# A change to a kernel

A Trainium2 kernel in raw Bass. Each change is traced through the code before it is run; then its result is given, and at the end why.

## The inputs

From the reference program:

~~~python
kernel_name = 'mk_gnn_ffn_d1_gnn_r32_b0df48'
~~~

The reference program's inputs, by name, type and shape:

~~~text
x: float32 [3125, 256]
src: int32 [50000]
dst: int32 [50000]
L0_gnn_W1: float32 [512, 512]
L0_gnn_b1: float32 [512]
L0_gnn_W2: float32 [512, 256]
L0_gnn_b2: float32 [256]
L0_ffn_gamma: float32 [256]
L0_ffn_beta: float32 [256]
L0_ffn_Wr: float32 [256, 8]
L0_ffn_br: float32 [8]
L0_ffn_W1: float32 [8, 256, 512]
L0_ffn_b1: float32 [8, 512]
L0_ffn_W2: float32 [8, 512, 256]
L0_ffn_b2: float32 [8, 256]
~~~

## The kernel

This version passes the check below. Parts that the changes do not touch are left out, as marked.

~~~python
from contextlib import ExitStack
import concourse.bass as bass
from concourse import mybir
F32 = mybir.dt.float32
F32R = mybir.dt.float32r
I32 = mybir.dt.int32
BF16 = mybir.dt.bfloat16
U16 = mybir.dt.uint16
ALU = mybir.AluOpType
ACT = mybir.ActivationFunctionType
AX = mybir.AxisListType
P = 128
EPS = 1e-5
DEG_EPS = 1e-8
UNROLL = 16
RING = 16
CREDIT = 16
GROUP = 4
TAGS = 4
AWAKE = (32, 32, 14, 6)
# ... lines 21 to 27 stand in the diff
EXPAND_AHEAD, SEED_AHEAD, HI_AHEAD, TILES_AHEAD = 3, 7, 5, 6
# ... lines 29 to 35 stand in the diff
    return n + 3
def freed(n):
    return n + 1
def after(n):
    return n + CREDIT + 1
def build(nc, x, src, dst, g_w1, g_b1, g_w2, g_b2, gamma, beta, wr, br, f_w1, f_b1, f_w2, f_b2, out):
    N, D = x.shape
    E = src.shape[0]
    H = g_w1.shape[1]
    NEXP = wr.shape[1]
    NT = ceil_div(N, P)
    TAIL = N - (NT - 1) * P
    EB = ceil_div(E, P)
    NS = ceil_div(EB + ceil_div(2 * NT, 3), GROUP) * GROUP
    NS_ALL = ceil_div(max(NS, EB), UNROLL) * UNROLL
    SC = ceil_div(NS_ALL + 1, P)
    ER = next(r for r in range(P, 0, -1) if E % r == 0)
    EC = E // ER
    NG = NS // GROUP
    MS = (2 * N + NEXP * (P - 1)) // P
# ... lines 56 to 62 stand in the diff
        return row(v).to_broadcast([P, n])
    q_rows = nc.dram_tensor("q_rows", (NT * P, H), F32, kind="Internal").ap()
    src_blocks = nc.dram_tensor("src_blocks", (EB + 1, P), I32, kind="Internal").ap()
    dst_blocks = nc.dram_tensor("dst_blocks", (EB + 1, P), I32, kind="Internal").ap()
    tile_of_slot = nc.dram_tensor("tile_of_slot", (SC, P), U16, kind="Internal").ap()
    rel_blocks = nc.dram_tensor("rel_blocks", (SC * P, P), BF16, kind="Internal").ap()
    xm_rows = nc.dram_tensor("xm_rows", (NT * P, D + TAGS), F32, kind="Internal").ap()
    ctx = ExitStack()
    with ctx:
        def sb(name, shape, dt=F32, stack=ctx):
            return stack.enter_context(nc.sbuf_tensor(name, shape, dt))
        def sem(name):
            return ctx.enter_context(nc.semaphore(name))
        bank = [ctx.enter_context(nc.psum_tensor(f"bank{i}", [P, 512], F32)) for i in range(3)]
        agg_ps = ctx.enter_context(nc.psum_tensor("agg_ps", [P, 2, 512], F32))
        deg_ps = ctx.enter_context(nc.psum_tensor("deg_ps", [P, 2, 512], F32))
        bank7 = ctx.enter_context(nc.psum_tensor("bank7", [P, 512], F32))
        def whole(name, shape, dt=F32, stack=ctx):
            return sb(name, shape, dt, stack)[tuple(slice(None) for _ in shape)]
# ... lines 82 to 84 left out
        before = sb("before", [P, P])
# ... lines 86 to 98 left out
        x_all = sb("x_all", [P, NT, D])
        w_wide = sb("w_wide", [P, KH * (D + NEXP)])
        w2g = w_wide[:].rearrange("p (k d) -> p k d", k=KH)
        w1d = w_wide[:, 0:KD * (H + NEXP)].rearrange("p (k h) -> p k h", k=KD)
        gain_rows = sb("gain_rows", [P, KD, 3, NEXP])
        gain_sum = sb("gain_sum", [P, 3, NEXP])
        rows_sb = sb("rows_sb", [P, 3, D])
# ... lines 106 to 111 left out
        p_hi = sb("p_hi", [P, NT, H], F32R, high_ctx)
        high_ctx.close()
        agg_all = sb("agg_all", [P, NT, H])
# ... lines 115 to 126 left out
        p_lo = sb("p_lo", [P, NT, H], F32R, edge_ctx)
        a_ctx = ExitStack()
        w1g = sb("w1g", [P, 2 * KD, H], F32, a_ctx)
        b1g = sb("b1g", [P, H], F32, a_ctx)
        xn_buf = sb("xn_buf", [P, 3, D], F32, a_ctx)
        q_buf = sb("q_buf", [P, Q_RING, H], F32, a_ctx)
        first_ok = whole("first_ok", [P, 32], F32, a_ctx)
# ... lines 134 to 171 left out
        gath = sb("gath", [P, RING, H], F32, b_ctx)
        h_hi = sb("h_hi", [P, HI_RING, H], F32R, b_ctx)
        h_lo = sb("h_lo", [P, LO_RING, H], F32R, b_ctx)
# ... lines 175 to 191 left out
        fw1 = sb("fw1", [P, NEXP, KD, H])
        fw2 = sb("fw2", [P, NEXP, KH, D])
        b1T = sb("b1T", [P, NEXP * KH])
        turn_i = sb("turn_i", [P, 2, MS], U16)
        b2f = sb("b2f", [P, NEXP, D])
# ... lines 197 to 211 left out
        aggT = sb("aggT", [P, 2, H], F32, c_ctx)
        bias_in = sb("bias_in", [P, 2, D], F32, c_ctx)
        xt = sb("xt", [P, XT_RING, D], F32, c_ctx)
# ... lines 215 to 224 left out
        tok = spare_part(tok_at, 6 * (D + TAGS)).rearrange("p (b d) -> p b d", b=6)
# ... lines 226 to 257 left out
        actT = sb("actT", [P, 2, H], F32, d_ctx)
        fw1_now = sb("fw1_now", [P, 2, KD, H], F32, d_ctx)
        tokT = sb("tokT", [P, 2, D], F32, d_ctx)
        y_out = sb("y_out", [P, 5, D], F32, d_ctx)
# ... lines 262 to 313 left out
        with nc.Block(no_gpsimd_drain=True) as block:
# ... lines 315 to 351 left out
                            load_rel(sp, q)
            @block.gpsimd
            def _(pool):
                pool.memset(zero_r[:].bitcast(F32), 0.0).then_inc(s_bc, 1)
                pool.memset(ones_mat[:], 1.0).then_inc(s_const, 1)
                pool.memset(eps_col[:], EPS).then_inc(s_const, 1)
                pool.memset(eps2_col[:], EPS * EPS).then_inc(s_const, 1)
                pool.wait_ge(s_const, 3)
                pool.affine_select(out=ident[:], in_=ones_mat[:], compare_op=ALU.is_equal, fill=0.0, base=0,
                                   pattern=[[-1, P]], channel_multiplier=1).then_inc(s_const, 1)
                pool.iota(limit[:, :], pattern=[[P, NT]], base=P, channel_multiplier=0,
                          allow_small_or_imprecise_dtypes=True).then_inc(s_const, 1)
                pool.iota(row_limit[:, :], pattern=[[0, 1]], base=P, channel_multiplier=P,
                          allow_small_or_imprecise_dtypes=True).then_inc(s_const, 1)
                pool.iota(iota_row[:], pattern=[[1, P]], base=0, channel_multiplier=0,
                          allow_small_or_imprecise_dtypes=True).then_inc(s_const, 1)
                pool.iota(slot_no[:], pattern=[[P, SC]], base=0, channel_multiplier=1,
                          allow_small_or_imprecise_dtypes=True).then_inc(s_const, 1)
                pool.iota(valid[:], pattern=[[P, NT]], base=0, channel_multiplier=1,
                          allow_small_or_imprecise_dtypes=True).then_inc(s_const, 1)
                pool.affine_select(out=before[:], in_=ones_mat[:], compare_op=ALU.is_gt, fill=0.0, base=0,
                                   pattern=[[1, P]], channel_multiplier=-1).then_inc(s_const, 1)
                pool.iota(first_ok[:, :], pattern=[[PARTS * HALF_PERIOD, 32]], base=FIRST_RING - (READY - 1) * PARTS * HALF_PERIOD, channel_multiplier=0,
                          allow_small_or_imprecise_dtypes=True).then_inc(s_const, 1)
                for k in range(2):
                    pool.memset(pad_i[0:1, k, :], -k).then_inc(s_const, 1)
                pool.memset(tile_hot[:].bitcast(F32), 0.0).then_inc(s_bc, 1)
                pool.wait_ge(s_bc, 2)
                pool.memset(tile_hot[:, NT:NT + 1].bitcast(F32), 1.0).then_inc(s_bc, 1)
                pool.memset(group_hot[:].bitcast(F32), 0.0).then_inc(s_bc, 1)
                pool.iota(down_nt[:], pattern=[[-1, NT + 1]], base=NT, channel_multiplier=0,
                          allow_small_or_imprecise_dtypes=True).then_inc(s_bc, 1)
                pool.wait_ge(s_bc, 5)
                pool.memset(group_hot[:, NG:NG + 1].bitcast(F32), 1.0).then_inc(s_bc, 1)
                pool.wait_ge(s_index, 1)
                pool.indirect_dma_start(out=edge_i[0:NT, :], out_offset=None, in_=dst_lines,
                                        in_offset=bass.IndirectOffsetOnAxis(ap=row_i[0:NT, :], axis=0)).then_inc(s_edge, 16)
                pool.wait_ge(s_dst, 16)
                pool.wait_ge(s_dst_next, 32)
                for k in range(2):
                    pool.tensor_copy(dense[0:ER, k, :], dense_i[0:ER, k, :]).then_inc(s_cast, 1)
                pool.wait_ge(s_cast, 2)
                pool.tensor_tensor(descent[0:ER, :], dense[0:ER, 0, :], dense[0:ER, 1, :], ALU.subtract).then_inc(s_cast, 1)
                pool.wait_ge(s_edge, 16)
# ... lines 396 to 406 left out
            def _(dve):
# ... lines 408 to 453 left out
                def count_in_rows():
# ... lines 455 to 464 left out
                    dve.sem_inc(s_cnt, 1)
                base = []
# ... lines 467 to 489 left out
                def add_slots():
# ... lines 491 to 498 left out
                    base.append(a_)
                def find_tiles():
                    then(dve.scalar_tensor_tensor(out=shift[:, 0:NT], in0=base[0][:, 0:NT], scalar=float(-P), in1=start_f[:, 0:NT],
                                                  op0=ALU.mult, op1=ALU.add))
                    then(dve.tensor_scalar(too_soon[:, NT:NT + 1], base[0][:, NT:NT + 1], float(NS), None, ALU.is_gt))
                    then(dve.tensor_tensor(too_soon[:, 0:NT], first_ok[:, 0:NT], base[0][:, 0:NT], ALU.is_gt))
                    now()
                    then(dve.tensor_reduce(soonest[:, :], too_soon[:, READY:NT + 1], AX.X, ALU.max))
                    then(dve.tensor_tensor(dshift[:, 0:NT - 1], shift[:, 1:NT], shift[:, 0:NT - 1], ALU.subtract))
                    then(dve.tensor_tensor(msk[:, :, :], base[0][:, 1:NT].unsqueeze(1).to_broadcast([P, SC, NT - 1]),
# ... lines 509 to 517 left out
                def find_blocks():
# ... lines 519 to 532 left out
                    dve.sem_inc(s_index, 1)
# ... lines 534 to 538 left out
                def first_table():
# ... lines 540 to 552 left out
                    dve.sem_inc(s_table, 1)
                def take_difference():
                    for k in range(2):
                        dve.wait_ge(s_w[k], 16)
                    dve.tensor_tensor(w1d[:, :, 0:H], w1g[:, 0:KD, :], w1g[:, KD:2 * KD, :], ALU.subtract).then_inc(s_wdiff, 1)
# ... lines 558 to 597 left out
            def _(actv):
                w1 = g_w1.rearrange("(k p) h -> p k h", p=P)
                actv.dma_start(w1g[:, KD:2 * KD, :], w1[:, KD:2 * KD, :]).then_inc(s_w[1], 16)
                actv.dma_start(b1g[:], bcast(g_b1, H)).then_inc(s_b1, 16)
# ... lines 602 to 605 left out
                def turn(t):
                    actv.wait_ge(s_xnT_ps, t + 1)
                    actv.activation(x_all[:, t, :], (bank7 if t % 2 else bank[2])[:, 0:D], ACT.Copy).then_inc(s_xnT, 1)
                def normalise(t):
                    k = next(k for k, (t0, n) in enumerate(parts) if t0 <= t < t0 + n)
# ... lines 611 to 624 left out
                for t in range(NT):
# ... lines 626 to 632 left out
                    if t == SUMS_AT + 7:
                        actv.wait_ge(s_const, 4)
                        actv.activation(ident_r[:], ident[:], ACT.Copy)
                    if t == SPREAD_AT + 2:
                        actv.wait_ge(s_table, 1)
                        actv.activation(rel_b, rel_rows, ACT.Copy).then_inc(s_relb, 1)
# ... lines 639 to 641 left out
                        actv.activation(rel_t[:], deg_ps[:, 0, :], ACT.Copy)
# ... lines 643 to 698 left out
        s_oh = sem("s_oh")
        s_ohT_ps = sem("s_ohT_ps")
        s_ohT = sem("s_ohT")
        s_exp = sem("s_exp")
        s_seed = sem("s_seed")
        s_zeroed = sem("s_zeroed")
        s_hi = sem("s_hi")
        s_lo = sem("s_lo")
        s_sum = sem("s_sum")
        s_closed = sem("s_closed")
        s_evac = sem("s_evac")
        s_w2g = sem("s_w2g")
        s_gtile_st = sem("s_gtile_st")
        s_gtile = sem("s_gtile")
        s_tile_f = sem("s_tile_f")
        s_gcol = sem("s_gcol")
        s_gcnt = sem("s_gcnt")
        s_deg = sem("s_deg")
# ... lines 717 to 722 stand in the diff
        z_bank = [bank[0][:], bank[1][:], bank7[:], deg_ps[:, 1, :], bank[2][:]]
        P_HALVES = PARTS * (NT - READY)
        HALVES = P_HALVES + KD + 1
        w2_turned = [x_all[:, NT - 5 + 2 * k:NT - 3 + 2 * k, :].rearrange("p a d -> p (a d)") for k in range(KD)]
        steps = []
        for j in range(NS):
            steps.append(("slot", j))
            if half_after(j) is not None and half_after(j) < HALVES:
                steps.append(("half", half_after(j)))
        step_at = {what: k for k, what in enumerate(steps)}
        def step_no(slot0, j):
            return step_at["slot", slot0 + j] if isinstance(slot0, int) else slot0 + (j + HALVES)
        def z_of(slot0, j):
            return z_bank[step_no(slot0, j) % FIRST_RING if isinstance(slot0, int) else (j + NS_ALL + HALVES) % Z_RING]
        def ring_of(slot0):
            return FIRST_RING if isinstance(slot0, int) else Z_RING
        def half_of(v, m):
            n = H // PARTS
            return v[:, READY + m // PARTS, m % PARTS * n:(m % PARTS + 1) * n]
        def half_bank(m):
            return z_bank[step_at["half", m] % FIRST_RING][:, 0:H // PARTS]
        def settle(eng):
            eng.sem_inc(s_settled[eng.engine], 1)
        def held(eng, v):
            return v if isinstance(v, int) else eng.snap(v)
        def wait_after(eng, s, n):
            if not isinstance(n, int) or n >= 0:
                eng.wait_ge(s, after(n))
        s_settled = {e.engine: sem(f"s_settled{k}") for k, e in enumerate((nc.gpsimd, nc.scalar, nc.tensor, nc.vector))}
        TRIPS = NS_ALL // UNROLL
        assert NS_ALL - NS < RING and NS % GROUP == 0 and UNROLL % RING == 0 and RING % Z_RING == 0
        passes, further, branched = {}, {}, {}
        no_groups = (NS_ALL - NS) // GROUP
        unused = {nc.vector.engine.name: ((s_lo, NS_ALL - NS), (s_oh, no_groups)),
                  nc.scalar.engine.name: ((s_seed, NS_ALL - NS), (s_hi, NS_ALL - NS), (s_ohT, no_groups)),
# ... lines 758 to 763 left out
        def further_passes(eng):
            name = eng.engine.name
            eng.br(f"over_{name}")
            with nc.body(f"further_{name}", parent=branched[name], valid_engines=[eng.engine]):
                for s, n in unused[name]:
                    eng.sem_inc(s, n)
# ... lines 770 to 773 left out
        def first_pass(eng, prologue, step, per_trip=None):
            prologue(0)
            for k, (kind, j) in enumerate(steps):
                if kind == "slot" and j % UNROLL == 0:
                    vals = per_trip(j, j) if per_trip else None
                step(k, kind, j, vals)
        def trips(eng, pass_i, prologue, step, per_trip=None):
            base = eng.snap(pass_i * NS_ALL)
            prologue(base)
            with eng.Fori(0, TRIPS - 1) as i:
                slot0 = eng.snap(base + i * UNROLL)
# ... lines 785 to 788 left out
            slot0 = eng.snap(base + (NS_ALL - UNROLL))
# ... lines 790 to 799 left out
        def tiles_there(eng, at, n):
            for c in range(at // P, min((at + n - 1) // P, SC - 1) + 1):
                eng.wait_ge(s_tiles[c], 16)
        with nc.Block(no_gpsimd_drain=True) as block:
            @block.sync
            def _(sp):
                def load_x(t):
                    if NT - 5 <= t < NT - 1:
                        sp.wait_ge(s_half_ps, HALVES)
                    else:
                        sp.wait_ge(s_half_ps, PARTS * max(1, t - READY + 1))
                    n = min(P, N - t * P)
                    sp.dma_start(x_all[0:n, t, :], x[t * P:t * P + n, :]).then_inc(s_xback, 16)
                for c in range(SC):
                    sp.dma_start(tile_row[0:1, c * P:(c + 1) * P], tile4_i[c:c + 1, :]).then_inc(s_tiles[c], 16)
                sp.dma_start(tile_of_slot[:, :], tile4_i[:]).then_inc(s_gtile_st, 16)
                sp.wait_ge(s_gtile_st, 16)
                sp.dma_start(group_tile[:], tile_of_slot.rearrange("c e -> (c e)")[0:NS].rearrange("(q k) -> q k", k=GROUP)).then_inc(s_gtile, 16)
                sp.dma_start(wr_sb[:], wr.rearrange("(k p) e -> p k e", p=P)).then_inc(s_gload, 16)
# ... lines 819 to 825 stand in the diff
                    if q % GROUP == 1 and q // GROUP <= NT - 5:
                        load_x(q // GROUP - 1)
                    if q == W2_AT:
                        sp.wait_ge(s_half_ps, P_HALVES)
                        sp.dma_start(w2g[:, :, 0:D], g_w2.rearrange("(k p) d -> p k d", p=P)).then_inc(s_w2g, 16)
                        load_x(NT - 1)
                for t in range(NT - 5, NT - 1):
                    load_x(t)
                sp.wait_ge(s_ohT, after(NG - 1))
                sp.dma_start(b2g, bcast(g_b2, D)).then_inc(s_b2g, 16)
            @block.gpsimd
            def _(pool):
                def fetch(j):
                    pool.indirect_dma_start(
                        out=gath[:, j % RING, :], out_offset=None, in_=q_rows[:, :],
                        in_offset=bass.IndirectOffsetOnAxis(ap=idx_t[:, j:j + 1], axis=0)).then_inc(s_g[j % RING], 16)
                def gathers(p):
                    if not isinstance(p, int):
                        pool.wait_ge(s_tab, p)
                        settle(pool)
                    before = held(pool, p * NS_ALL)
                    for j in range(NS if isinstance(p, int) else NS_ALL):
                        wait_after(pool, s_seed, before + (j - RING))
                        if isinstance(p, int):
# ... lines 850 to 861 left out
                    for j in range(NS, NS_ALL):
                        fetch(j)
                    with pool.Fori(1, n) as p:
                        gathers(p)
            @block.vector
            def _(dve):
                for m in (s_lo, s_oh):
                    dve.sem_inc(m, CREDIT)
                here = [None]
                def build_oh(slot0, q, freed_by_hi=False):
                    if not freed_by_hi:
                        wait_after(dve, s_sum, slot0 + (q - 3) * GROUP - 1)
                    local = here[0] + q * GROUP
                    for k in range(GROUP):
                        ins = dve.tensor_scalar(oh[:, q % 4, k, :], iota_row[:], rel_t[:, bass.ds(local + k, 1)], None, ALU.is_equal)
                    ins.then_inc(s_oh, 1)
                def build_ohT(q):
                    dve.wait_ge(s_rel[q % REL_RING], 16 * (q // REL_RING + 1))
                    wait_after(dve, s_exp, (q - 1) * GROUP - 1)
                    dve.tensor_scalar(ohT[:, q % 2, :, :].rearrange("p g e -> p (g e)"), rel_all[q % REL_RING], slot_no[:, 0:1],
                                      None, ALU.is_equal).then_inc(s_ohT, 1)
                def split_lo(slot0, j):
                    wait_after(dve, s_hi, step_no(slot0, j))
                    if not isinstance(slot0, int):
                        wait_after(dve, s_sum, slot0 + j - LO_RING)
                    dve.scalar_tensor_tensor(out=h_lo[:, j % LO_RING, :], in0=z_of(slot0, j), scalar=0.0,
                                             in1=h_hi[:, j % HI_RING, :].bitcast(F32), op0=ALU.max, op1=ALU.subtract).then_inc(s_lo, 1)
                def low_p(t):
                    dve.wait_ge(s_phi, t + 1)
                    dve.tensor_tensor(p_lo[:, t, :], z_bank[t], p_hi[:, t, :].bitcast(F32), ALU.subtract).then_inc(s_plo, 1)
                def gain_columns():
                    dve.wait_ge(s_gload, 16 * 5)
                    for k in range(KD):
                        for n, (rows, by) in enumerate(((wr_sb[:, k, :], 0), (wr_sb[:, k, :], 1), (gain_rows[:, k, 0, :], 2))):
                            if n == 2:
                                dve.wait_ge(s_gain, 2 * k + 1)
                            ins = dve.tensor_scalar(gain_rows[:, k, n, :], rows, gain_T[:, by, k:k + 1], None, ALU.mult)
                            if n != 1:
# ... lines 900 to 906 stand in the diff
                        dve.sem_inc(s_lo, 1)
                        return
                    if m == HALVES - 1:
                        dve.tensor_copy(gain_sum[:], full[:, KH * NEXP:(KH + 3) * NEXP].rearrange("p (n e) -> p n e", n=3)).then_inc(s_gain, 1)
                        dve.wait_ge(s_gain, 2 * KD + 1)
                        dve.tensor_tensor(gain_sum[:, 1, :], gain_sum[:, 1, :], br_sb[:], ALU.add)
                        dve.tensor_copy(w2g[:, :, D:], full[:, 0:KH * NEXP].rearrange("p (k e) -> p k e", k=KH)).then_inc(s_lo, 1)
                        return
                    n = H // PARTS
                    if m % PARTS == PARTS - 1:
                        dve.tensor_scalar(x_gain[:, READY + m // PARTS, :], full[:, n:n + NEXP],
                                          std[:, READY + m // PARTS:READY + m // PARTS + 1], None, ALU.mult)
# ... lines 919 to 924 stand in the diff
                    count = [0]
                    def step(ins):
                        count[0] += 1
                        ins.then_inc(s_bdve, 1)
                        dve.wait_ge(s_bdve, seq + count[0])
                    dve.wait_ge(s_closed, after(p - 1))
                    for j in range(NS, NS_ALL):
                        dve.wait_ge(s_g[j % RING], 16 * (NS_ALL // RING))
                    step(dve.tensor_scalar(ttmp[:], tsort[:], pass_no[:], -1.0, ALU.subtract, ALU.mult))
                    step(dve.tensor_scalar(ttmp[:], ttmp[:], unsorted[:], None, ALU.mult))
                    step(dve.tensor_tensor(ttab[:], tsort[:], ttmp[:], ALU.add))
                    step(dve.tensor_tensor(ttab[:], ttab[:], past_end[:], ALU.max))
                    step(dve.tensor_scalar(ttmp[:], ttab[:], float(P), None, ALU.mult))
                    for c in range(SC):
                        step(dve.tensor_scalar(rel_rows[:, c, :], dst_rows[:, c, :], ttmp[:, c:c + 1], None, ALU.subtract))
                    step(dve.tensor_scalar(pass_no[:], pass_no[:], 1.0, None, ALU.add))
                    dve.sem_inc(s_relr, 1)
                    dve.wait_ge(s_relT, p)
                    step(dve.tensor_copy(rel_t[:], bank[2][:]))
                    step(dve.tensor_copy(tile4_i[:], bank7[0:SC, 0:P]))
                    dve.sem_inc(s_tab, 1)
                    assert count[0] <= 16
                    for _ in range(16 - count[0]):
                        dve.sem_inc(s_bdve, 1)
# ... lines 949 to 958 left out
                def one_pass(p):
                    if not isinstance(p, int):
                        table(p)
                    def prologue(base):
                        here[0] = 0
                        build_oh(base, 0)
                        if isinstance(base, int):
                            for t in range(READY):
                                low_p(t)
                        build_oh(base, 1)
                        if isinstance(base, int):
                            for q in range(2):
                                build_ohT(q)
                        build_oh(base, 2)
                    def first(k, kind, j, vals):
                        if kind == "half":
# ... lines 975 to 991 left out
                    if isinstance(p, int):
# ... lines 993 to 997 left out
                dve.wait_ge(s_sum, after(NS - 1))
                branch_to_further(dve, one_pass)
            @block.scalar
            def _(actv):
                for m in (s_hi, s_ohT, s_closed, s_seed, s_evac):
                    actv.sem_inc(m, CREDIT)
                actv.wait_ge(s_bc, 6)
                for t in range(READY):
                    actv.wait_ge(s_p_ps, t + 1)
                    actv.activation(p_hi[:, t, :], z_bank[t], ACT.Copy).then_inc(s_phi, 1)
                actv.wait_ge(s_zeroed, FIRST_RING)
                def copy_ohT(slot0, q):
                    wait_after(actv, s_ohT_ps, (slot0 + q * GROUP) // GROUP)
                    wait_after(actv, s_exp, slot0 + (q - 1) * GROUP - 1)
                    actv.activation(ohT[:, q % 2, :, :], bank[2][:].rearrange("p (g e) -> p g e", g=GROUP),
                                    ACT.Copy).then_inc(s_ohT, 1)
                def seed(slot0, j):
                    wait_after(actv, s_lo, step_no(slot0, j) - ring_of(slot0))
# ... lines 1016 to 1021 stand in the diff
                        actv.sem_inc(s_hi, 1)
# ... lines 1023 to 1030 stand in the diff
                    actv.activation(h_hi[:, j % HI_RING, :], z_of(slot0, j), ACT.Relu).then_inc(s_hi, 1)
                def close_group(j, vals):
                    if j == NS - 1:
                        close(j - j % UNROLL, j % UNROLL, vals, last=True)
                    elif j % GROUP == GROUP - 1 or j == NS - 2:
                        close(j - j % UNROLL, j % UNROLL, vals, first=j // GROUP * GROUP % UNROLL)
                def close(slot0, j, vals, last=False, first=None):
                    wait_after(actv, s_sum, slot0 + j)
                    if not isinstance(slot0, int):
                        settle(actv)
                    cur, nxt = vals[j if first is None else first], vals[j + 1]
                    with actv.If(nxt > cur):
                        par = actv.snap(cur % 2)
                        actv.activation(agg_all[:, bass.ds(cur, 1), :], agg_ps[:, bass.ds(par, 1), :], ACT.Copy).then_inc(s_evac, 2 if last else 1)
                        if last:
                            actv.wait_ge(s_evac, cur * 2 + (CREDIT + 2))
                            settle(actv)
                            return
                        actv.wait_ge(s_evac, cur * 2 + (CREDIT + 1))
                        settle(actv)
                        actv.activation(agg_ps[:, bass.ds(par, 1), :],
                                        zero_r[:, 0:1].bitcast(F32).unsqueeze(1).to_broadcast([P, 1, H]), ACT.Copy).then_inc(s_evac, 1)
                        actv.wait_ge(s_evac, cur * 2 + (CREDIT + 2))
                        settle(actv)
                def one_pass(p):
                    if not isinstance(p, int):
# ... lines 1057 to 1061 left out
                        actv.wait_ge(s_zeroed, p + FIRST_RING)
                    def prologue(base):
                        if isinstance(base, int):
# ... lines 1065 to 1067 left out
                        for q in range(2):
                            copy_ohT(base, q)
                        for j in range(-SEED_AHEAD, 0):
                            fill(base, j, False)
                            if j == -2:
                                copy_ohT(base, 2)
                    def per_trip(local0, slot0):
                        if isinstance(slot0, int):
# ... lines 1076 to 1084 left out
                    def fill_first(k):
                        if 0 <= k + HI_AHEAD < len(steps):
                            kind, j = steps[k + HI_AHEAD]
                            if kind == "half":
# ... lines 1089 to 1091 left out
                        if k + FIRST_SEED_AHEAD < len(steps):
                            kind, j = steps[k + FIRST_SEED_AHEAD]
                            if kind == "slot":
                                seed(0, j)
                    def first(k, kind, j, vals):
                        fill_first(k)
                        if kind == "half":
# ... lines 1099 to 1110 left out
                    if isinstance(p, int):
# ... lines 1112 to 1114 left out
                    actv.sem_inc(s_closed, 1)
# ... lines 1116 to 1119 left out
            def _(pe):
                for m in (s_ohT_ps, s_exp, s_sum):
                    pe.sem_inc(m, CREDIT)
                pe.wait_ge(s_bc, 6)
                pe.wait_ge(s_wdiff, 1)
                for t in range(READY):
                    for k in range(KD):
                        ins = pe.matmul(z_bank[t], x_all[:, t, k * P:(k + 1) * P], w1d[:, k, 0:H], start=(k == 0), stop=(k == KD - 1))
# ... lines 1128 to 1131 left out
                for j in [*range(READY, FIRST_RING), *range(READY)]:
                    if j < READY:
# ... lines 1134 to 1141 left out
                    ins.then_inc(s_ohT_ps, 1)
                def count_group(q):
                    wait_after(pe, s_oh, q)
                    pe.matmul(deg_ps[0:NG, 0, :], group_hot[:, NG - q:2 * NG - q], oh[:, q % 4, :, :],
                              start=False, stop=True, skip_group_check=True).then_inc(s_ohT_ps, 1)
                def expand(slot0, j, tile):
                    if j % GROUP == 0 or not isinstance(slot0, int):
                        wait_after(pe, s_ohT, (slot0 + j - j % GROUP) // GROUP)
                    wait_after(pe, s_seed, slot0 + j)
                    w = ohT[:, (j // GROUP) % 2, j % GROUP, :]
                    z = z_of(slot0, j)
                    pe.matmul(z, w, p_hi[:, tile, :], start=False, stop=True, skip_group_check=True)
                    pe.matmul(z, w, p_lo[:, tile, :], start=False, stop=True, skip_group_check=True).then_inc(s_exp, 1)
                def rest(full, at):
                    return pe.matmul(full[:, at:H], zero_r[:], zero_r[:, 0:1].to_broadcast([P, H - at]),
                                     start=False, stop=True, skip_group_check=True)
                def half_product(m):
                    wait_after(pe, s_lo, step_at["half", m] - FIRST_RING)
                    n = H // PARTS
                    full = z_bank[step_at["half", m] % FIRST_RING]
                    if m == HALVES - 1:
                        wait_after(pe, s_hi, step_at["half", m - 1])
                        for h in range(KH):
                            for k in range(KD):
                                pe.matmul(full[:, h * NEXP:(h + 1) * NEXP], w2_turned[k][:, h * P:(h + 1) * P], gain_rows[:, k, 0, :],
                                          start=(h + k == 0), stop=(k == KD - 1), skip_group_check=True)
                        for k in range(KD):
                            pe.matmul(full[:, KH * NEXP:(KH + 3) * NEXP], ones_mat[:], gain_rows[:, k, :, :],
                                      start=False, stop=(k == KD - 1), skip_group_check=True)
                        ins = rest(full, (KH + 3) * NEXP)
                    elif m >= P_HALVES:
                        pe.wait_ge(s_w2g, 16)
                        d = (m - P_HALVES) * P
                        for h in range(KH):
                            ins = pe.matmul(full[:, h * P:(h + 1) * P], w2g[:, h, d:d + P], ident[:], start=(h == 0), stop=True,
                                            skip_group_check=True)
                    else:
                        last = m % PARTS == PARTS - 1
                        at = m % PARTS * n
                        wide = n + (NEXP if last else 0)
                        for k in range(KD):
                            pe.matmul(full[:, 0:wide], x_all[:, READY + m // PARTS, k * P:(k + 1) * P],
                                      w1d[:, k, at:at + wide], start=(k == 0), stop=(k == KD - 1))
                        if m == PARTS - 1:
                            pe.wait_ge(s_gcols, KD)
                            for r in range(READY):
                                for k in range(KD):
                                    pe.matmul(full[:, wide:wide + NEXP], x_all[:, r, k * P:(k + 1) * P], w1d[:, k, H:H + NEXP],
# ... lines 1190 to 1192 left out
                    ins.then_inc(s_half_ps, 1)
                def sum_edges(slot0, j, tile, until=None):
                    wait_after(pe, s_lo, step_no(slot0, j))
                    if not isinstance(slot0, int):
# ... lines 1197 to 1202 left out
                    if not isinstance(slot0, int):
# ... lines 1204 to 1213 left out
                def one_pass(p):
                    if not isinstance(p, int):
# ... lines 1216 to 1225 left out
                    def prologue(base):
                        for q in range(2):
                            if isinstance(base, int):
                                count_group(q)
                            else:
                                turn_oh(base, q)
                        if isinstance(base, int):
                            tiles_there(pe, 0, TILES_AHEAD)
                        tiles = load_tiles(mybir.EngineType.PE, 0, TILES_AHEAD)
                        if isinstance(base, int):
                            known.update(enumerate(tiles))
                        if isinstance(base, int):
# ... lines 1238 to 1240 left out
                        for j in range(-EXPAND_AHEAD, 0):
                            fill(base, j, False, tiles)
                    def per_trip(local0, slot0):
                        if isinstance(slot0, int):
# ... lines 1245 to 1247 left out
                    def tile_of(slot0, j, tiles):
                        return known[slot0 + j] if isinstance(slot0, int) and slot0 + j in known else tiles[j]
                    def load_next(slot):
                        at = slot + TILES_AHEAD
# ... lines 1252 to 1256 left out
                        for k in [k for k in known if k <= slot]:
                            del known[k]
                    def fill_first(k):
                        if 0 <= k + FIRST_EXPAND_AHEAD < len(steps):
                            kind, j = steps[k + FIRST_EXPAND_AHEAD]
                            if kind == "slot":
                                expand(0, j, known[j])
                    def first(k, kind, j, vals):
                        if kind == "slot" and j % GROUP == 0 and j // GROUP + 2 < NG:
                            count_group(j // GROUP + 2)
                        fill_first(k)
                        if kind == "slot":
                            sum_edges(0, j, known[j], known[(j, j + GROUP - 2)[j % GROUP]] if j % GROUP < 2 else None)
                        if k + HALF_AHEAD < len(steps) and steps[k + HALF_AHEAD][0] == "half":
                            half_product(steps[k + HALF_AHEAD][1])
                        if kind == "slot" and j % GROUP == 0:
# ... lines 1273 to 1276 left out
                    def one(slot0, j, last, vals):
# ... lines 1278 to 1281 left out
                        if isinstance(slot0, int) and j % GROUP == 0:
                            load_next(slot0 + j)
                    if isinstance(p, int):
# ... lines 1285 to 1331 left out
        with nc.Block(no_gpsimd_drain=True) as block:
            @block.sync
            def _(sp):
# ... lines 1335 to 1337 left out
                def store_xt(t):
                    sp.wait_ge(s_xt, t + 1)
                    sp.dma_start(xm_rows[t * P:(t + 1) * P, 0:D], xt[:, t % XT_RING, :]).then_inc(s_xt_st[t % XT_RING], 16)
                def load_expert(e):
                    sp.dma_start(fw1[:, e, :, :], f_w1[e].rearrange("(k p) h -> p k h", p=P)).then_inc(s_fw, 16)
                    sp.dma_start(fw2[:, e, :, :], f_w2[e].rearrange("(k p) d -> p k d", p=P)).then_inc(s_fw, 16)
# ... lines 1344 to 1351 left out
                for e in range(NEXP):
                    sp.dma_start(b2f[:, e, :], f_b2[e:e + 1, :].to_broadcast([P, D])).then_inc(s_bias, 16)
# ... lines 1354 to 1356 left out
                sp.dma_start(xm_rows.rearrange("(t p) d -> p t d", p=P)[:, :, D:], tags[:, :, :]).then_inc(s_tags, 16)
# ... lines 1358 to 1364 left out
            def _(dve):
# ... lines 1366 to 1380 left out
                dve.sem_inc(s_scaled, 1)
# ... lines 1382 to 1386 left out
                def residual(t):
                    dve.wait_ge(s_gnn, t + 1)
                    dve.scalar_tensor_tensor(out=logit[:, t, :], in0=agg_ps[:, t % 2, D:D + NEXP], scalar=rdeg[:, t:t + 1],
                                             in1=x_gain[:, t, :], op0=ALU.mult, op1=ALU.add).then_inc(s_logit, 1)
                    dve.wait_ge(s_res, t + 1)
                    dve.scalar_tensor_tensor(out=x_all[:, t, :], in0=agg_ps[:, t % 2, 0:D], scalar=rdeg[:, t:t + 1],
# ... lines 1393 to 1406 left out
                def finish_logits(n, t0, t1):
                    part = slice(t0, t1)
                    shape = [P, t1 - t0, NEXP]
# ... lines 1410 to 1412 left out
                    if n == 1:
                        then(dve.tensor_tensor(score[:, part, :], top[:, 2, part].unsqueeze(2).to_broadcast(shape),
                                               gain_sum[:, 0, :].unsqueeze(1).to_broadcast(shape), ALU.mult))
# ... lines 1416 to 1418 left out
                    if n == 3:
                        dve.wait_ge(s_rstd, t1)
                        then(dve.tensor_tensor(logit[:, part, :], logit[:, part, :], rstd2[:, part].unsqueeze(2).to_broadcast(shape), ALU.mult))
                    if n == 4:
                        then(dve.tensor_tensor(logit[:, part, :], logit[:, part, :], gain_sum[:, 1, :].unsqueeze(1).to_broadcast(shape), ALU.add))
# ... lines 1424 to 1429 left out
                def choose(n, t0, t1):
                    k, part = n // 5 % 2, slice(t0, t1)
                    shape = [P, t1 - t0, NEXP]
# ... lines 1433 to 1444 left out
                    if step == 1:
                        then(dve.tensor_tensor(score2[:, part, :], seen, top[:, k, part].unsqueeze(2).to_broadcast(shape), ALU.is_equal))
                    if step == 2:
                        then(dve.tensor_tensor(score2[:, part, :], score2[:, part, :], expert_down.unsqueeze(1).to_broadcast(shape), ALU.mult))
                    if step == 3:
                        then(dve.tensor_reduce(tags[:, part, 2 + k], score2[:, part, :], AX.X, ALU.max))
                    if step == 4:
                        then(dve.tensor_tensor(choice, score2[:, part, :], tags[:, part, 2 + k].unsqueeze(2).to_broadcast(shape), ALU.is_equal))
# ... lines 1453 to 1485 left out
                dve.sem_inc(s_diff, 1)
# ... lines 1487 to 1495 left out
                dve.sem_inc(s_value, 1)
# ... lines 1497 to 1525 left out
                for k, (op, v) in enumerate(((ALU.arith_shift_right, 7), (ALU.bitwise_and, P - 1))):
# ... lines 1527 to 1546 left out
                dve.sem_inc(s_listed, 1)
# ... lines 1548 to 1568 left out
            def _(pool):
                def constants():
                    for v, pattern, base, up in ((eidx[:, :], [[P, MS]], 0, 0), (pair1[:, :, :], [[0, 2], [P, NT]], 1, 1),
# ... lines 1572 to 1574 left out
                        pool.iota(v, pattern=pattern, base=base, channel_multiplier=up,
# ... lines 1576 to 1598 left out
            def _(actv):
                def copy_aggT(t):
                    actv.wait_ge(s_aggT_ps, t + 1)
                    wait_count(actv, s_gnn, t - 1)
                    actv.activation(aggT[:, t % 2, :], bank[t % 2][:], ACT.Copy).then_inc(s_aggT, 1)
# ... lines 1604 to 1622 left out
                for batch in range(2 * NT // BATCH):
                    c = batch * BATCH
                    actv.wait_ge(s_slot_oh, batch + 1)
                    for k in range(BATCH):
                        actv.activation(slot_val[batch % MARKS][:, k, :], slot_oh[batch % MARKS][:, k, :], ACT.Copy,
                                        scale=pair1[:, c // NT, c % NT + k:c % NT + k + 1]).then_inc(s_named, 1)
            @block.tensor
            def _(pe):
# ... lines 1631 to 1635 left out
                def product(t):
                    pe.wait_ge(s_aggT, t + 1)
                    wait_count(pe, s_x1, t - 1)
                    for k in range(KH):
                        ins = pe.matmul(agg_ps[:, t % 2, 0:D + NEXP], aggT[:, t % 2, k * P:(k + 1) * P], w2g[:, k, :],
# ... lines 1641 to 1674 left out
        def load_experts(engine, i):
# ... lines 1676 to 1678 left out
            return {i + k: v for k, v in enumerate(vals)}
        with nc.Block(no_gpsimd_drain=True) as block:
            @block.gpsimd
            def _(pool):
# ... lines 1683 to 1686 left out
                def load_turns(k, i):
# ... lines 1688 to 1690 left out
                    return {i + n: v for n, v in enumerate(vals)}
# ... lines 1692 to 1716 left out
            def _(dve):
# ... lines 1718 to 1723 left out
                def weigh(i):
                    dve.wait_ge(s_tok[i % TOK], 16 * (i // TOK + 1))
                    dve.scalar_tensor_tensor(out=w_now[:, i % 2, 0:2], in0=tok[:, i % TOK, D + 2:D + 4], scalar=code_slot[:, i:i + 1],
                                             in1=tok[:, i % TOK, D:D + 2], op0=ALU.is_equal, op1=ALU.mult).then_inc(s_pair, 1)
# ... lines 1728 to 1733 left out
                for i in range(MS):
# ... lines 1735 to 1739 left out
                    dve.tensor_tensor(y_out[:, i % OUTS, :], agg_ps[:, i % 2, 0:D], b2f[:, experts[i], :], ALU.add).then_inc(s_y2, 1)
# ... lines 1741 to 1748 left out
            def _(actv):
# ... lines 1750 to 1766 left out
                actv.activation(b1T[:], agg_ps[:, 1, 0:NEXP * KH], ACT.Copy).then_inc(s_b1T, 1)
# ... lines 1768 to 1778 left out
            def _(pe):
# ... lines 1780 to 1796 left out
                def second_product(i):
# ... lines 1798 to 1803 left out
                    for k in range(KH):
                        ins = pe.matmul(agg_ps[:, i % 2, 0:D], actT[:, i % 2, k * P:(k + 1) * P], fw2[:, experts[i], k, :],
# ... lines 1806 to 1821 left out
def kernel(**inputs):
# ... lines 1823 to 1827 left out
    for name in _INS:
        a = np.ascontiguousarray(inputs[name])
        arrays[f"in_{name}"] = a
        args.append(nc.dram_tensor(f"in_{name}", a.shape, mybir.dt.from_np(a.dtype), kind="ExternalInput").ap())
    n, d = inputs["x"].shape
# ... lines 1833 to 1836 left out
~~~

## The check

Each version is built for the chip and then run in the instruction-level simulator with its race detector on. The run must end, and the outputs must be finite and agree with the reference within bounds. A version can fail by a data race, a semaphore race, a deadlock, NaN or inf, wrong values, a read of memory that it has not written, or a refusal by the build. The simulator fills memory that was never written with NaN and refuses most reads of bytes that still belong to an earlier tile.

## Change 1, to the kernel above

~~~diff
--- before.py
+++ after.py
@@ -21,7 +21,9 @@
 WAKE, CONST_AT = 2, 4
 FIRST_WAKE, NEXT_WAKE = 18, 3
 READY, PARTS = 2, 2
-HALF_PERIOD = 8
+NODE_TILES = 25
+HALF_PERIOD = 4
+W2_GAP = 5
 REL_RING = 3
 Q_RING = 4
 HI_RING = LO_RING = Z_RING = 4
@@ -29,7 +31,10 @@
 FIRST_RING, HALF_AHEAD, FIRST_EXPAND_AHEAD, FIRST_SEED_AHEAD = 5, 5, 4, 8
 XT_RING = 4
 def half_after(j):
-    return j // HALF_PERIOD if j % HALF_PERIOD == HALF_PERIOD - 1 else None
+    if j % HALF_PERIOD != HALF_PERIOD - 1:
+        return None
+    m, halves = j // HALF_PERIOD, PARTS * (NODE_TILES - READY)
+    return m if m < halves else m - W2_GAP if m >= halves + W2_GAP else None
 def ceil_div(a, b):
     return -(-a // b)
 def done(n):
@@ -56,7 +61,7 @@
     MS += -MS % 4
     KD, KH = D // P, H // P
     BATCH = 5
-    assert NT % 2 == 1 and 2 * H == 1024 and D == 256 and f_w1.shape[2] == H and f_w2.shape[2] == D
+    assert NT == NODE_TILES and NT % 2 == 1 and 2 * H == 1024 and D == 256 and f_w1.shape[2] == H and f_w2.shape[2] == D
     def row(v):
         return v.rearrange("(a n) -> a n", a=1)
     def bcast(v, n):
@@ -717,6 +722,7 @@
         s_b2g = sem("s_b2g")
         s_gload = sem("s_gload")
         s_half_ps = sem("s_half_ps")
+        s_high = sem("s_high")
         s_xback = sem("s_xback")
         s_gain = sem("s_gain")
         s_gcols = sem("s_gcols")
@@ -819,7 +825,7 @@
                 sp.dma_start(br_sb[:], bcast(br, NEXP)).then_inc(s_gload, 16)
                 for k, v in enumerate((gamma, beta, g_b2)):
                     sp.dma_start(gain_T[:, k, :], v.rearrange("(k p) -> p k", p=P), allow_slow_non_contiguous=True).then_inc(s_gload, 16)
-                W2_AT = HALF_PERIOD * P_HALVES // GROUP + 2
+                W2_AT = HALF_PERIOD * P_HALVES // GROUP + 1
                 for q in range(REL_RING, NG):
                     sp.wait_ge(s_ohT, after(q - REL_RING))
                     load_rel(sp, q)
@@ -900,7 +906,11 @@
                                 ins.then_inc(s_gain, 1)
                         dve.tensor_copy(w1d[:, k, H:H + NEXP], gain_rows[:, k, 0, :]).then_inc(s_gcols, 1)
                 def low_half(m):
-                    wait_after(dve, s_hi, step_at["half", m])
+                    if m < P_HALVES:
+                        dve.wait_ge(s_half_ps, m + 1)
+                        dve.tensor_copy(half_of(p_hi, m), half_bank(m)).then_inc(s_high, 1)
+                    else:
+                        wait_after(dve, s_hi, step_at["half", m])
                     full = z_bank[step_at["half", m] % FIRST_RING]
                     if P_HALVES <= m < HALVES - 1:
                         wait_after(dve, s_lo, step_at["half", m] - 1)
@@ -919,6 +929,7 @@
                     if m == PARTS - 1:
                         for k in range(READY):
                             dve.tensor_scalar(x_gain[:, k, :], full[:, n + (1 + k) * NEXP:n + (2 + k) * NEXP], std[:, k:k + 1], None, ALU.mult)
+                    dve.wait_ge(s_high, m + 1)
                     dve.tensor_tensor(half_of(p_lo, m), half_bank(m), half_of(p_hi, m).bitcast(F32), ALU.subtract).then_inc(s_lo, 1)
                 def table(p):
                     seq = dve.snap(p * 16 - 16)
@@ -1016,6 +1027,9 @@
                     actv.wait_ge(s_g[j % RING], gather_count(slot0, j))
                     actv.activation(z_of(slot0, j), gath[:, j % RING, :], ACT.Copy).then_inc(s_seed, 1)
                 def high_half(m):
+                    if m < P_HALVES:
+                        actv.sem_inc(s_hi, 1)
+                        return
                     actv.wait_ge(s_half_ps, m + 1)
                     if m == HALVES - 1:
                         wait_after(actv, s_hi, step_at["half", m] - 1)
@@ -1023,8 +1037,6 @@
                         return
                     if m >= P_HALVES:
                         actv.activation(w2_turned[m - P_HALVES], z_bank[step_at["half", m] % FIRST_RING], ACT.Copy).then_inc(s_hi, 1)
-                        return
-                    actv.activation(half_of(p_hi, m), half_bank(m), ACT.Copy).then_inc(s_hi, 1)
                 def relu_hi(slot0, j):
                     wait_after(actv, s_exp, slot0 + j)
                     wait_after(actv, s_sum, slot0 + j - HI_RING)
~~~

### Trace

1. The diff, hunk by hunk.
 - Constants: `HALF_PERIOD` 8 to 4, plus `NODE_TILES = 25` and `W2_GAP = 5`. This touches `steps`, `first_ok` and `W2_AT`.
 - `half_after`: halves with m < 46 keep their place, and the later ones move by five periods.
 - Assert: `NT == NODE_TILES`.
 - New semaphore `s_high`.
 - `W2_AT`: `+ 2` becomes `+ 1`.
 - `low_half`: for m < `P_HALVES` the Vector engine waits on `s_half_ps`, copies `half_bank(m)` into `half_of(p_hi, m)` and increments `s_high`. It no longer waits on `s_hi` there.
 - `low_half`, tail: `dve.wait_ge(s_high, m + 1)` before the subtraction into `p_lo`.
 - `high_half`: for m < `P_HALVES` the Scalar engine now does only `actv.sem_inc(s_hi, 1)` and returns. The activation into `p_hi` is gone.

2. Step numbers. `READY = 2` and `PARTS = 2` give `P_HALVES = 2*23 = 46`. `KD = 2` gives `HALVES = 49`. Half m follows slot 4m+3 for m < 46, so half 0 is after slot 3, half 1 after slot 7 and half 45 after slot 183. For j = 187 to 203 the raw m is 46 to 50, and the function returns None. For j = 207, 211 and 215 it returns 46, 47 and 48. `steps` begins slots 0..3 at indices 0..3, half 0 at 4, slots 4..7 at 5..8, half 1 at 9. All 49 halves exist if NS exceeds 215; the old layout ended at slot 391, so the need fell. This closes.

3. Is the table of earliest slots still right? `first_ok` for tile t is 5 + 4·2·(t−1), so tile 2 is allowed from slot 13. Its second half is m = 1 at step 9. Slot 13 is step 16 (halves 0, 1 and 2 precede it). `seed` waits `s_lo` for step 16−5 = 11, past step 9, and `expand` waits on `s_seed`. The half's last `s_lo` increment comes from the `p_lo` subtraction, which itself waited on `s_high`. Both `p_hi` and `p_lo` are therefore complete before that matmul.

4. Does the new w2 load arrive safely? `W2_AT = 4*46//4 + 1 = 47`. The load waits `s_half_ps >= 46`, which is after the last reader of `w1d` in the first 46 halves. Half 45 is issued five steps ahead, near slot 179. Loading the rel line of group 47 needs `s_ohT` of group 44, and stalling there withholds only later groups. Half 46 at slot 207 waits `s_w2g`. No cycle shows in the printed lines. The place where `gain_columns` is called is left out, so its timing against half 1 cannot be traced.

5. The Vector copy into `p_hi`. The bank is filled by `half_product`, whose last matmul increments `s_half_ps`; the wait for m+1 covers it. Vector may read PSUM and write SBUF. `p_hi` is F32R, and the Vector engine also writes the F32R tensors `p_lo` and `h_lo`. The read-back in the subtraction is the same-engine case that the Trainium skill's VectorE page says needs a semaphore, and `s_high` supplies it: half m waits for m+1 increments, one per half, all completion-attached. Only one copy is outstanding at a time. Halves 46 to 48 return before that wait. The bank is reused at step+5 behind `s_lo`. Closed.

6. The Scalar side: is the bare `actv.sem_inc(s_hi, 1)` ordered with the activations that also increment `s_hi`? `relu_hi` ends with `actv.activation(h_hi[...], ...).then_inc(s_hi, 1)`, which fires at completion. The skill's PSUM page says that sequencer-only semaphore operations wait only for earlier instructions to be dispatched, not to complete. The bare increment may therefore land ahead of an earlier relu's increment.

7. By hand for half 0. `s_hi` starts at `CREDIT = 16`. Relus for slots 0, 1 and 2 bring it to 19; slot 3 should bring it to 20 and the half to 21. `HI_AHEAD = 5` places step 3 at k = −2 and half 0 at k = −1. The printed `fill_first` puts `seed` for step 6 between them; it waits `s_lo` for step 1 and a gather count. That covers the relu of slot 1, not that of slot 3. The seed activation sits behind the relu in the engine queue, but the sequencer may go on to the increment. So `s_hi` can be 20 from slots 0..2 plus the bare increment while slot 3's activation is still writing `h_hi[:, 3, :]`.

8. Who waits for 20? `split_lo(0, 3)` has `wait_after(dve, s_hi, 3)`, that is `s_hi >= 3+17 = 20`. It then reads `h_hi[:, 3, :]`. The wait can be met by the half's increment instead of the relu's.

9. A middle trip and the last. Half 20 follows slot 83, at step 83+20+1 = 104. Where no wait of `close` on `s_evac` comes between, its bare increment can be issued while the relu of step 103 is in flight, and `split_lo(0, 83)` waits 120, reachable early in the same way. Half 45 at step 229 behaves alike after slot 183. The lines between a relu and the half may contain waits of `close_group`: the one on `s_sum` is for an earlier slot, whose sum depends on its own `split_lo`, several steps behind, and does not cover the latest relu; those on `s_evac`, inside `actv.If(nxt > cur)`, follow an activation behind that relu and do cover it, but only where a tile ends.

10. Does some guard remain in `high_half`? The branch for m = 48 does `wait_after(actv, s_hi, step_at["half", m] - 1)` and only then lets `actv.sem_inc(s_hi, 1)` run, so every earlier increment is in. `low_half` does likewise with `wait_after(dve, s_lo, step - 1)` before `dve.sem_inc(s_lo, 1)`. The new early return precedes both `actv.wait_ge(s_half_ps, m + 1)` and the self-wait. Formerly the half's increment was attached to an activation, in FIFO order behind the relu. Nothing in the new branch replaces that order. The callers in lines 1089-1091 are left out, and no printed line in the new branch supplies the wait.

11. Weighing. The schedule of halves, the w2 load and the `p_hi` handover close on printed lines. The unguarded sequencer increment of `s_hi` leaves the wait of `split_lo` satisfiable by the wrong increment, at those of the 46 halves where no wait on `s_evac` comes between. The race on `h_hi` is its consequence, so the expected report is a semaphore race. The remaining doubt is an unseen wait by the caller.

Verdict before the run: it fails with a semaphore race (chance of passing: 17 in 100).

### Result

The version failed with a semaphore race.

~~~text
SemaphoreRace: Activation (I-7567) increments semaphore 179:s_hi from 20 to 21 and is not ordered after DVE (I-5789)'s wait for it >= 19, which can be met by Activation (I-7558) (incremented it to 19) and also by this update: on hardware the wait may pass after either.
~~~

## Trying a fix

Steps 6 and 10 found it. The increment of s_hi from 20 to 21 is the bare `actv.sem_inc(s_hi, 1)` of half 0; the threshold 19 is `split_lo` of slot 2, one slot before step 7's example. The new branch needs the self-wait that m = 48 has.

~~~diff
--- before.py
+++ after.py
@@ -1029,4 +1029,5 @@
                 def high_half(m):
                     if m < P_HALVES:
+                        wait_after(actv, s_hi, step_at["half", m] - 1)
                         actv.sem_inc(s_hi, 1)
                         return
~~~

For half 0 the wait is for 3 + 17 = 20, so the bare increment follows every increment counted by the waits for 19 and 20. The earlier relus already stand in the same queue and wait for nothing that follows them, so no cycle should arise. Counts are unchanged. The main risk is a hidden second fault: half 1 now comes at step 9, and the call of `gain_columns` is not printed. Chance of passing: 80 in 100.

The patched version deadlocked.

~~~text
DeadlockException: Deadlock detected!
simulate(): machine quiescent with 37 timeline(s) still parked — deadlock:
  core 0 I-1242: parked on SemWait { wait: SyncWait { sync_type: semaphore, id: 177, ant_name: Some("s_seed"), wait_mode: sem_ge_imm, wait_value: Some(25), wait_reg: None }, receive_overhead_ns: 8 }
  core 0 I-13792: parked on DeviceAcquire { device: Engine { engine: PE, component: WAIT_STAGE }, role: OTHER, parts: DeviceParts { mask: 65535, mode: 0 } }
  core 0 I-13792: parked on SemWait { wait: SyncWait { sync_type: semaphore, id: 180, ant_name: Some("s_lo"), wait_mode: sem_ge_imm, wait_value: Some(21), wait_reg: None }, receive_overhead_ns: 29 }
  core 0 I-13793: parked on DeviceAcquire { device: Engine { engine: PE, component: WAIT_STAGE }, role: OTHER, parts: DeviceParts { mask: 65535, mode: 0 } }
[cut]
~~~

### A second try, on top of the first

The semaphore race is gone; a deadlock that it hid now shows. I-13792 on PE waits for s_lo >= 21, which is `half_product(1)`: step 9 - `FIRST_RING` 5 + 17. That is the increment of `low_half(0)` at step 4, whose Vector copy first waits for `s_half_ps` >= 1. `first` issues a half when its step is k + `HALF_AHEAD`. With `HALF_AHEAD` 5 and k from 0, step 4 is never reached; period 8 had half 0 at step 8, so `HALF_PERIOD = 4` set this off. The wait for s_seed >= 25 follows: slot 8's seed needs s_lo >= 22. The trace is cut there. A lookahead of 4 issues half 0 at k = 0, level with `FIRST_EXPAND_AHEAD`. Half 1 also reads w1d's gain columns before its own `s_gcols` wait; the earlier half weakens any other order, so that wait moves ahead of the read.

~~~diff
--- before.py
+++ after.py
@@ -29,5 +29,5 @@
 HI_RING = LO_RING = Z_RING = 4
 EXPAND_AHEAD, SEED_AHEAD, HI_AHEAD, TILES_AHEAD = 3, 7, 5, 6
-FIRST_RING, HALF_AHEAD, FIRST_EXPAND_AHEAD, FIRST_SEED_AHEAD = 5, 5, 4, 8
+FIRST_RING, HALF_AHEAD, FIRST_EXPAND_AHEAD, FIRST_SEED_AHEAD = 5, 4, 4, 8
 XT_RING = 4
 def half_after(j):
@@ -1193,9 +1193,10 @@
                         at = m % PARTS * n
                         wide = n + (NEXP if last else 0)
+                        if m == PARTS - 1:
+                            pe.wait_ge(s_gcols, KD)
                         for k in range(KD):
                             pe.matmul(full[:, 0:wide], x_all[:, READY + m // PARTS, k * P:(k + 1) * P],
                                       w1d[:, k, at:at + wide], start=(k == 0), stop=(k == KD - 1))
                         if m == PARTS - 1:
-                            pe.wait_ge(s_gcols, KD)
                             for r in range(READY):
                                 for k in range(KD):
~~~

Half 0 is issued at k = 0 and every later half at its step minus 4, when the wait on s_lo for the bank's earlier user is already met by the sum of step k. The moved wait stood in the same half with no increment between, so it adds no cycle. The remaining risk is the unprinted call of `gain_columns`: if it comes after `low_half(1)`, half 1 still deadlocks on `s_gcols`. Chance of passing: 66 in 100.

The patched version passed the check.

The pass confirms that half 0 was never issued and that the self-wait orders the bare increments; the version was not run on a chip. Both faults are cured, not quieted. The Scalar sequencer now waits for its latest relu at 46 halves, and halves are issued one step later. No run tested the move of the `s_gcols` wait alone; "the earlier half weakens any other order" is a guess at left-out lines.

## Why change 1 failed

The deciding rule is on the Trainium skill's PSUM page: a sequencer-only semaphore operation waits for earlier instructions to be dispatched, not completed. Before the change the increment of each of the first 46 halves hung on an activation, behind the relus in Scalar's FIFO queue. By that page a chip could be harmed (not run): `split_lo` could read `h_hi` early, and Vector and Scalar could read one z bank together.

The second fault follows from a rule of the code. A loop that starts at k = 0 and issues the half at k + `HALF_AHEAD` reaches no step below `HALF_AHEAD`. The first half's step must be at least that number, or the prologue must issue it; the deadlock shows that the left-out prologue lines did not. A wait for a product that no instruction issues never ends, whatever the order elsewhere.

The trace in hindsight. The forecast was right for the first fault, and steps 6 and 7 decided it. The result settles the doubt of step 11 for the reported increment: no left-out caller line ordered it. The second fault was missed. Step 2 had half 0 at index 4 and step 4 had the five-step lead, but the two were never compared, so step 11's claim that the schedule of halves closes was wrong. Step 4 left the call of `gain_columns` untraced; the patched version's pass shows no cycle through it.

To carry over. When work moves to another engine and its counted increment becomes a bare `sem_inc`, check, for each wait that does not count it, that it is ordered after the increments which that wait counts or after the wait itself, or take it out of the count. When a schedule moves work earlier, compare its first step with every lookahead that issues it.
